# A change to a kernel

A Trainium2 kernel in raw Bass. Each change is traced through the code before it is run; then its result is given, and at the end why.

## The inputs

From the reference program:

~~~python
kernel_name = 'mk_lm_tower_d4_tok_ids512_r4_46eee4'
~~~

The reference program's inputs, by name, type and shape:

~~~text
x: int32 [2, 1024]
L0_tok_feature_table: float32 [121, 37]
L0_tok_special_embed: float32 [4, 128]
L0_tok_W1: float32 [37, 64]
L0_tok_b1: float32 [64]
L0_tok_W2: float32 [64, 128]
L0_tok_b2: float32 [128]
L0_attn_Wq: float32 [128, 128]
L0_attn_bq: float32 [128]
L0_attn_Wk: float32 [128, 128]
L0_attn_bk: float32 [128]
L0_attn_Wv: float32 [128, 128]
L0_attn_bv: float32 [128]
L0_ffn_fc1_w: float32 [512, 128]
L0_ffn_fc1_b: float32 [512]
L0_ffn_fc2_w: float32 [64, 512]
L0_ffn_fc2_b: float32 [64]
L1_attn_w_attn: float32 [128, 1544]
L1_attn_w_proj: float32 [512, 128]
L1_ffn_ln_g: float32 [128]
L1_ffn_ln_b: float32 [128]
L1_ffn_w_r: float32 [8, 128]
L1_ffn_b_r: float32 [8]
L1_ffn_W1: float32 [8, 128, 512]
L1_ffn_b1: float32 [8, 512]
L1_ffn_W2: float32 [8, 512, 128]
L1_ffn_b2: float32 [8, 128]
L2_attn_w_qkv: float32 [384, 128]
L2_attn_w_proj: float32 [128, 128]
L2_attn_b_proj: float32 [128]
L2_ffn_pos_w: float32 [128, 1, 3]
L2_ffn_pos_b: float32 [128]
L2_ffn_qkv_w: float32 [384, 128]
L2_ffn_qkv_b: float32 [384]
L2_ffn_wo_w: float32 [128, 128]
L2_ffn_wo_b: float32 [128]
L3_attn_Lambda_re: float32 [64]
L3_attn_Lambda_im: float32 [64]
L3_attn_B: float32 [64, 128, 2]
L3_attn_C: float32 [128, 64, 2]
L3_attn_D: float32 [128]
L3_attn_log_step: float32 [64]
L3_ffn_gate_w: float32 [128, 16]
L3_ffn_gate_b: float32 [16]
L3_ffn_shared_w1: float32 [128, 192]
L3_ffn_shared_b1: float32 [192]
L3_ffn_shared_w2: float32 [96, 128]
L3_ffn_shared_b2: float32 [128]
L3_ffn_shared_act: float32 [5]
L3_ffn_expert_w1: float32 [16, 128, 192]
L3_ffn_expert_b1: float32 [16, 192]
L3_ffn_expert_w2: float32 [16, 96, 128]
L3_ffn_expert_b2: float32 [16, 128]
L3_ffn_expert_act: float32 [16, 5]
~~~

## The kernel

This version passes the check below. Parts that the changes do not touch are left out, as marked.

~~~python
from contextlib import ExitStack
import numpy as np
import concourse.bass as bass
from concourse import mybir
F32 = mybir.dt.float32
I32 = mybir.dt.int32
ACT = mybir.ActivationFunctionType
ALU = mybir.AluOpType
AX = mybir.AxisListType
P = 128
D = 128
B = 2
S = 1024
N = B * S
TILES = N // P
CH = S // P
VOC = 121
EPS = 1e-5
BANK = 512
# ... lines 20 to 30 left out
class Core:
    pass
# ... lines 33 to 36 left out
RET_H, RET_D = 8, 64
CONST_COLS = {"ident": 128, "interp": 128, "pairmean": 128, "one": 128, "sel8": 8 * 128, "ropecos": S, "ropesin": S,
              "expand": 256, "pid": 1, "quarter": 4, "lower8": 64, "lower16": 256}
def constants():
    out = {}
    out["ident"] = np.eye(P, dtype=np.float32)
    half, pos = D // 2, np.linspace(0.0, 1.0, D, dtype=np.float32) * np.float32(D // 2 - 1)
# ... lines 44 to 49 left out
    pair = np.arange(D) // 2
# ... lines 51 to 69 left out
def layernorm(nc, m, name, src, dst, dstT, gain=None, shift=None):
    with ExitStack() as ctx:
# ... lines 72 to 75 left out
        chain, var_ready, pool_step, normed, turned = (sem(x) for x in ("chain", "var_ready", "pool_step", "normed", "turned"))
# ... lines 77 to 121 left out
def load_stage(nc, m, w):
    with ExitStack() as ctx:
# ... lines 124 to 136 left out
        turned, copied = sem("w_turned"), sem("w_copied")
# ... lines 138 to 191 left out
def stage_l0_tables(nc, m, w):
    with ExitStack() as ctx:
        def sb(name, shape, dt=F32):
            return ctx.enter_context(nc.sbuf_tensor(f"l0_{name}", shape, dt))
# ... lines 196 to 199 left out
        qT, kT, v = sb("qT", [P, VOC]), sb("kT", [P, VOC]), sb("v", [VOC, D + 1])
# ... lines 201 to 212 left out
        ps_s = ctx.enter_context(nc.psum_tensor("l0_ps_s", [P, BANK], F32))
# ... lines 214 to 290 left out
        def _(dve):
            steps = [0]
# ... lines 293 to 336 left out
def stage_l0_ffn(nc, m, w):
    NP = N // 2
    with ExitStack() as ctx:
        def sb(name, shape, dt=F32):
            return ctx.enter_context(nc.sbuf_tensor(f"l0f_{name}", shape, dt))
# ... lines 342 to 346 left out
        ps_s = ctx.enter_context(nc.psum_tensor("l0f_ps_s", [P, 2, BANK], F32))
        ps_h = ctx.enter_context(nc.psum_tensor("l0f_ps_h", [P, 2, BANK], F32))
        ps_c = ctx.enter_context(nc.psum_tensor("l0f_ps_c", [P, 2, BANK], F32))
        ps_o = ctx.enter_context(nc.psum_tensor("l0f_ps_o", [P, 2, BANK], F32))
        pairs_summed, pairs_copied = sem("pairs_summed"), sem("pairs_copied")
        hid_ready, hid_done, out_ready, out_done, dup = (sem(x) for x in ("hid_ready", "hid_done", "out_ready", "out_done", "dup"))
# ... lines 353 to 388 left out
        def _(act):
# ... lines 390 to 392 left out
            for i in range(8):
                b, c = i // 4, i % 4
                act.wait_ge(hid_ready, i + 1)
                act.activation(hid[:, c, b * BANK:(b + 1) * BANK], ps_h[:, i % 2, :], ACT.Gelu,
                               bias=m.fc1_b[:, c:c + 1]).then_inc(hid_done, 1)
# ... lines 398 to 416 left out
        def sb(name, shape, dt=F32):
            return ctx.enter_context(nc.sbuf_tensor(f"l1_{name}", shape, dt))
# ... lines 419 to 428 left out
def l1_gates(nc, m, r):
    with ExitStack() as ctx:
        def sb(name, shape, dt=F32):
            return ctx.enter_context(nc.sbuf_tensor(f"l1g_{name}", shape, dt))
# ... lines 433 to 490 left out
        def _(dve):
            steps = [0]
# ... lines 493 to 509 left out
            for b in range(B):
                lg = ps_g[0:RET_H, 2 * b:2 * b + 2, :].rearrange("p g n -> p (g n)")
                to = r.LT[0:RET_H, b * S:(b + 1) * S]
# ... lines 513 to 529 left out
def l1_heads(nc, m, r):
# ... lines 531 to 534 left out
    with ExitStack() as ctx:
        def sb(name, shape, dt=F32):
            return ctx.enter_context(nc.sbuf_tensor(f"l1h_{name}", shape, dt))
# ... lines 538 to 573 left out
        def _(pe):
# ... lines 575 to 578 left out
            with pe.Fori(0, B) as b:
                def rope(hp, n):
                    job, kind, half = 4 * hp + n, n // 2, n % 2
# ... lines 582 to 659 left out
        def _(dve):
            for signal in (a_used, b_used, k_ready, *wide_free, y_used, diag_ready):
                dve.sem_inc(signal, FROM)
            with dve.Fori(0, B) as b:
                def rope(hp, n):
                    job, half = 4 * hp + n, n % 2
# ... lines 666 to 681 left out
                def gap(h, _):
# ... lines 683 to 690 left out
                    dve.sem_inc(wide_free[job % 2], 1)
                def off(h, j):
# ... lines 693 to 697 left out
                    dve.tensor_tensor(sq[:, h % 2, OFF[j]:OFF[j] + width].rearrange("p (i t) -> p i t", t=P),
                                      wide[:, job % 2, 0:width].rearrange("p (i t) -> p i t", t=P),
                                      r.keyfade[:, bass.ds(b, 1), j, j + 1:CH, h].rearrange("p a i -> p (a i)").unsqueeze(2)
                                      .broadcast_to([P, CH - 1 - j, P]), ALU.mult).then_inc(scaled, 1)
                    dve.wait_ge(scaled, b * 7 * RET_H + 7 * h + j + 1)
                    dve.sem_inc(wide_free[job % 2], 1)
# ... lines 704 to 742 left out
        def _(act):
            with act.Fori(0, B) as b:
# ... lines 745 to 747 left out
                def diag(h, _):
# ... lines 749 to 753 left out
                    act.sem_inc(wide_free[job % 2], 1)
# ... lines 755 to 762 left out
                for g in range(CH // 2):
# ... lines 764 to 766 left out
                    act.activation(yT[:, g % 2, :, :].rearrange("p e n -> p (e n)"), wide[:, job % 2, :], ACT.Copy).then_inc(yT_ready, 1)
                    act.wait_ge(yT_ready, b * 4 + g + 1)
                    act.sem_inc(wide_free[job % 2], 1)
        @block.gpsimd
        def _(pool):
# ... lines 772 to 774 left out
            pool.sem_inc(q_ready, FROM)
# ... lines 776 to 795 left out
def router(nc, m, r, name, E, wrT, lower, extra):
    G = E + extra
    with ExitStack() as ctx:
        def sb(x, shape, dt=F32):
            return ctx.enter_context(nc.sbuf_tensor(f"{name}_{x}", shape, dt))
# ... lines 801 to 807 left out
        logits, exps, dve_step, turned, copied, biased, bias_used, b2_in = (
            sem(k) for k in ("logits", "exps", "dve_step", "turned", "copied", "biased", "bias_used", "b2_in"))
# ... lines 810 to 816 left out
        def _(pe):
# ... lines 818 to 822 left out
            ins.then_inc(logits, 1)
            pe.wait_ge(dve_step, 12)
            for t in range(TILES):
                ins = pe.transpose(ps_g[0:G, t // 4, (t % 4) * P:(t % 4 + 1) * P], r.gates[:, t, :], m.ident)
                if t % 4 == 3:
                    ins.then_inc(turned, 1)
# ... lines 829 to 838 left out
        def _(act):
            act.wait_ge(dve_step, 4)
            act.activation(r.gates[:, :, 0:E], lg[:, :, :], ACT.Exp).then_inc(exps, 1)
            for g in range(4):
                act.wait_ge(turned, g + 1)
                act.activation(gT[:, g * BANK:(g + 1) * BANK], ps_g[0:G, g, :], ACT.Copy).then_inc(copied, 1)
        @block.vector
        def _(dve):
            steps = [0]
            def link(ins):
                steps[0] += 1
                ins.then_inc(dve_step, 1)
                dve.wait_ge(dve_step, steps[0])
# ... lines 852 to 855 left out
            dve.wait_ge(logits, 1)
# ... lines 857 to 879 left out
def l1_experts(nc, m, r):
    E, UNITS = 8, 8
    with ExitStack() as ctx:
        def sb(name, shape, dt=F32):
            return ctx.enter_context(nc.sbuf_tensor(f"l1e_{name}", shape, dt))
# ... lines 885 to 894 left out
        def _(sp):
            with sp.Fori(0, E // 2) as it:
                for k in range(2):
                    e = it * 2 + k
                    sp.wait_ge(down_ready, FROM + it * UNITS)
                    sp.dma_start(w1[:, k, :], r.W1_dram[bass.ds(e, 1), :, :].rearrange("e p f -> p (e f)")).then_inc(slot_in[k], 16)
                    sp.dma_start(w2[:, k, :, :], r.W2_dram[bass.ds(e, 1), :, :].rearrange("e (c p) d -> p (e c) d", p=P)).then_inc(slot_in[k], 16)
# ... lines 902 to 904 left out
        def _(pe):
            pe.sem_inc(down_ready, FROM)
# ... lines 907 to 930 left out
        def _(act):
            act.sem_inc(hid_ready, FROM)
            act.activation(prime[:, :], m.pid, ACT.Gelu)
            with act.Fori(0, E // 2) as it:
                for u in range(UNITS):
                    act.wait_ge(down_ready, FROM + it * UNITS + max(u - 1, 0))
                    for c in range(4):
                        act.wait_ge(up_ready, it * 32 + 4 * u + c + 1)
                        act.activation(hid[:, u % 2, c, :], ps_u[:, c, :], ACT.Gelu, bias=b1[:, u // 4, c:c + 1]).then_inc(hid_ready, 1)
        @block.vector
        def _(dve):
            dve.sem_inc(down_used, FROM)
# ... lines 943 to 954 left out
        def sb(name, shape, dt=F32):
            return ctx.enter_context(nc.sbuf_tensor(f"l1f_{name}", shape, dt))
# ... lines 957 to 980 left out
def stage_l2_attn(nc, m, w):
    H, HW, ROLL, WIN = 8, 16, 32, 64
    with ExitStack() as ctx:
        def sb(name, shape, dt=F32):
            return ctx.enter_context(nc.sbuf_tensor(f"l2_{name}", shape, dt))
# ... lines 986 to 1001 left out
        oT = sb("oT", [P, S])
# ... lines 1003 to 1005 left out
        ps_t = ctx.enter_context(nc.psum_tensor("l2_ps_t", [P, BANK], F32))
        ps_g = ps_q[:, :, 0:2 * P].rearrange("p q (a n) -> p q a n", a=2)
        ps_o = ctx.enter_context(nc.psum_tensor("l2_ps_o", [P, BANK], F32))
        qkv_ready, qkv_in, qk_ready = (sem(x) for x in ("qkv_ready", "qkv_in", "qk_ready"))
        dve_step, exps, o_ready, o_turned, oT_in, moved, yT_in, out_ready, out_used = (
            sem(x) for x in ("dve_step", "exps", "o_ready", "o_turned", "oT_in", "moved", "yT_in", "out_ready", "out_used"))
# ... lines 1012 to 1014 left out
        def _(pe):
            pe.wait_ge(const_in, 32)
            for signal in (moved, out_ready, o_turned):
                pe.sem_inc(signal, FROM)
            for b in range(B):
                for g in range(2 * b, 2 * b + 2):
# ... lines 1021 to 1028 left out
                    pe.wait_ge(o_ready, FROM + g + 1)
                    if g >= 1:
                        pe.wait_ge(oT_in, g)
                    for t in range(4):
                        ins = pe.transpose(ps_t[:, t * P:(t + 1) * P], o[:, t, :], m.ident)
                    ins.then_inc(o_turned, 1)
                pe.wait_ge(oT_in, 2 * b + 2)
# ... lines 1036 to 1042 left out
                for g in range(2 * b, 2 * b + 2):
                    if g >= 1:
                        pe.wait_ge(out_used, g)
# ... lines 1046 to 1049 left out
                    ins.then_inc(out_ready, 1)
        @block.scalar
        def _(act):
            act.activation(prime[:, :], m.pid, ACT.Exp, scale=-1.0)
            with act.Fori(0, B) as b:
                for half in range(2):
                    g = b * 2 + half
                    act.wait_ge(qkv_ready, g + 1)
                    act.wait_ge(o_ready, FROM + g)
                    act.activation(qkv[:, :, :], ps_q[:, :, 0:3 * D], ACT.Copy).then_inc(qkv_in, 1)
                    act.wait_ge(dve_step, FROM + g * STEPS + 6)
                    act.activation(e[:, :, :, :], s[:, :, :, :], ACT.Exp, scale=float(HW) ** -0.5).then_inc(exps, 1)
                    act.wait_ge(o_turned, FROM + g + 1)
                    act.wait_ge(moved, FROM + b)
                    if half == 0:
                        act.activation(oT[:, S - ROLL:S], ps_t[:, 0:ROLL], ACT.Copy)
                        act.activation(oT[:, 0:BANK - ROLL], ps_t[:, ROLL:BANK], ACT.Copy).then_inc(oT_in, 1)
                    else:
                        act.activation(oT[:, BANK - ROLL:S - ROLL], ps_t[:, :], ACT.Copy).then_inc(oT_in, 1)
                act.wait_ge(moved, FROM + b + 1)
                act.wait_ge(out_ready, FROM + b * 2)
                of = ps_g.rearrange("p q a (k r) -> p q a k r", r=8)
                to = yT[:, ROLL:ROLL + S].rearrange("p (k h r) -> p k h r", h=H, r=8)
                for h in range(H):
                    act.activation(to[:, 0:15, h, :], of[:, h // 2, h % 2, 0:15, :], ACT.Copy)
                for half in range(2):
                    place = (to[:, 15, 0:4, :] if half == 0 else yT[:, 0:ROLL].rearrange("p (h r) -> p h r", r=8))
# ... lines 1077 to 1079 left out
        def _(pool):
            with pool.Fori(0, 2 * B) as g:
                pool.wait_ge(qkv_in, g + 1)
                for t in range(4):
                    pool.wait_ge(dve_step, FROM + g * STEPS + max(t - 1, 0))
                    q = qkv[:, t, 0:D].rearrange("p (h d) -> p h d", h=H).unsqueeze(2).broadcast_to([P, H, H, HW])
                    k = qkv[:, t, D:2 * D].rearrange("p (h d) -> p h d", h=H).unsqueeze(1).broadcast_to([P, H, H, HW])
                    pool.tensor_tensor(qk[:, t % 2, :, :, :], q, k, ALU.mult).then_inc(qk_ready, 1)
        @block.vector
        def _(dve):
            for signal in (o_ready, dve_step):
                dve.sem_inc(signal, FROM)
            with dve.Fori(0, B) as b:
                for half in range(2):
                    g = b * 2 + half
                    steps = [0]
                    def link(ins):
                        steps[0] += 1
                        ins.then_inc(dve_step, 1)
                        dve.wait_ge(dve_step, FROM + g * STEPS + steps[0])
# ... lines 1100 to 1104 left out
                    wide_mx = mx1.unsqueeze(2).broadcast_to([P, 4 * H, H])
# ... lines 1106 to 1111 left out
                    dve.wait_ge(o_turned, FROM + g)
                    for t in range(4):
                        a = e[:, t, :, :].unsqueeze(2).broadcast_to([P, H, HW, H])
                        v = qkv[:, t, 2 * D:3 * D].rearrange("p (g d) -> p d g", g=H).unsqueeze(1).broadcast_to([P, H, HW, H])
                        link(dve.tensor_tensor(av[:, t % 2, :, :, :], a, v, ALU.mult))
                        link(dve.tensor_reduce(o[:, t, :], av[:, t % 2, :, :, :].rearrange("p h d g -> p (h d) g"), AX.X, ALU.add))
                    dve.sem_inc(o_ready, 1)
                for half in range(2):
                    g = b * 2 + half
                    dve.wait_ge(out_ready, FROM + g + 1)
                    hh = m.h[:, bass.ds(g * 4, 4), :]
                    dve.tensor_tensor(hh, hh, ps_o[:, :].rearrange("p (t d) -> p t d", t=4), ALU.add).then_inc(out_used, 1)
TOPK = 16
TH, TW = 8, 16
def stage_l2_ffn(nc, m, w):
    layernorm(nc, m, "ln_l2f", m.h, m.xn, m.xnT)
    with ExitStack() as ctx:
        def sb(name, shape, dt=F32):
            return ctx.enter_context(nc.sbuf_tensor(f"t_{name}", shape, dt))
        r = Core()
        r.xc = sb("xc", [P, N])
        r.v = sb("v", [P, TILES, TH, TW + 1])
        r.wpad = sb("wpad", [P, 2, 2, P])
        r.bpad = sb("bpad", [P, 2, 2])
        r.wo_b = sb("wo_b", [1, D])
        topk_prepare(nc, m, r, w)
        topk_attend(nc, m, r)
def topk_prepare(nc, m, r, w):
    with ExitStack() as ctx:
        def sb(name, shape, dt=F32):
            return ctx.enter_context(nc.sbuf_tensor(f"tp_{name}", shape, dt))
# ... lines 1143 to 1151 left out
        def _(sp):
# ... lines 1153 to 1155 left out
            sp.dma_start(r.wo_b[:, :], row(w["L2_ffn_wo_b"])).then_inc(loaded, 16)
            sp.wait_ge(loaded, 64)
        @block.gpsimd
        def _(pool):
            pool.memset(r.v[:, :, :, TW:TW + 1], 1.0)
            pool.memset(r.wpad[:, :, :, :], 0.0).then_inc(pool_step, 1)
# ... lines 1162 to 1164 left out
            for kind in range(2):
                pool.tensor_copy(r.wpad[:, kind, :, :].rearrange("p g (h x) -> p (g h) x", x=32)[:, :, 0:TW],
                                 m.wqkv3[:, kind, :].rearrange("p (gh d) -> p gh d", d=TW)).then_inc(pool_step, 1)
                pool.tensor_copy(brow[:, kind, :, :].rearrange("p g (h x) -> p (g h) x", x=32)[:, :, 0:TW],
                                 qkvb[:, kind * D:(kind + 1) * D].rearrange("p (gh d) -> p gh d", d=TW)).then_inc(pool_step, 1)
        @block.tensor
        def _(pe):
            pe.wait_ge(pool_step, 6)
            for n in range(4):
                ins = pe.matmul(ps_b[:, n:n + 1], brow[0:1, n // 2, n % 2, :], m.one[0:1, 0:1], start=True, stop=True)
            ins.then_inc(b_ready, 1)
            pe.wait_ge(dve_step, 6)
            for t in range(TILES):
                if t >= 2:
                    pe.wait_ge(v_done, t - 1)
                pe.matmul(ps_v[:, t % 2, 0:D], r.xc[:, t * P:(t + 1) * P], m.wqkv3[:, 2, :], start=True, stop=False)
                pe.matmul(ps_v[:, t % 2, 0:D], m.one[0:1, :], qkvb[:, 2 * D:3 * D], start=False, stop=True).then_inc(v_ready, 1)
        @block.scalar
        def _(act):
            for t in range(TILES):
                act.wait_ge(v_ready, t + 1)
                act.activation(r.v[:, t, :, 0:TW], ps_v[:, t % 2, 0:D].rearrange("p (h d) -> p h d", h=TH), ACT.Copy).then_inc(v_done, 1)
        @block.vector
        def _(dve):
            steps = [0]
            def link(ins):
                steps[0] += 1
                ins.then_inc(dve_step, 1)
                dve.wait_ge(dve_step, steps[0])
            dve.wait_ge(loaded, 64)
            mid = posw[:, 1:2]
            link(dve.tensor_scalar(mid, mid, 1.0, None, ALU.add))
            link(dve.tensor_scalar(r.xc[:, :], m.xnT[:, :], mid, posb[:, 0:1], ALU.mult, ALU.add))
            for b in range(B):
                a, z = b * S, (b + 1) * S
                link(dve.scalar_tensor_tensor(r.xc[:, a + 1:z], m.xnT[:, a:z - 1], posw[:, 0:1], r.xc[:, a + 1:z], ALU.mult, ALU.add))
                link(dve.scalar_tensor_tensor(r.xc[:, a:z - 1], m.xnT[:, a + 1:z], posw[:, 2:3], r.xc[:, a:z - 1], ALU.mult, ALU.add))
            dve.wait_ge(b_ready, 1)
            dve.tensor_copy(r.bpad[:, :, :].rearrange("p a b -> p (a b)"), ps_b[:, 0:4])
def topk_attend(nc, m, r):
    SC = float(D) ** -0.5
    PAIR, FIRST, AHEAD = 2 * TH, 8, 3
    KEPT = 4
    nc.disable_value_cache = True
    with ExitStack() as ctx:
# ... lines 1210 to 1216 stand in the diff
        left = sb("left", [P, 4, S])
        ex = sb("ex", [P, 4, S])
        exT = sb("exT", [P, 2, CH, P])
        acc = sb("acc", [P, 2, P])
        rden, o, oT = sb("rden", [P, TH]), sb("o", [P, D]), sb("oT", [P, D])
        prime = sb("prime", [P, 1])
        ps_s = ctx.enter_context(nc.psum_tensor("ta_ps_s", [P, 2, S], F32))
        ps_t = ctx.enter_context(nc.psum_tensor("ta_ps_t", [P, S], F32))
        ps_o = ctx.enter_context(nc.psum_tensor("ta_ps_o", [P, BANK], F32))
        ps_p = ctx.enter_context(nc.psum_tensor("ta_ps_p", [P, BANK], F32))
        proj_ready, proj_done, q_in, v_in = sem("proj_ready"), sem("proj_done"), sem("q_in"), sem("v_in")
        max_done = [sem("first_max"), sem("second_max")]
        s_ready, s_free, first_out, left_ready, left_exp, kept, turned, exT_in = (
            sem(x) for x in ("s_ready", "s_free", "first_out", "left_ready", "left_exp", "kept", "turned", "exT_in"))
        acc_out, acc_turned = sem("acc_out"), sem("acc_turned")
# ... lines 1232 to 1407 stand in the diff
                    dve.wait_ge(rden_ready, tile + 1)
# ... lines 1409 to 1424 stand in the diff
        def sb(name, shape, dt=F32):
            return ctx.enter_context(nc.sbuf_tensor(f"l3_{name}", shape, dt))
        r = Core()
        r.B, r.C, r.D = sb("B", [ST, D, 2]), sb("C", [P, ST, 2]), sb("D", [P, 1])
        r.par = sb("par", [P, 3])
        r.w1, r.w2, r.v1, r.v2, r.dd = (sb(x, [P, P]) for x in ("w1", "w2", "v1", "v2", "dd"))
        r.cos, r.sin, r.fade = sb("cos", [P, S]), sb("sin", [P, S]), sb("fade", [P, 1])
        r.par_in = signals(nc, m, "l3_")("par_in")
        with nc.Block() as block:
            @block.sync
            def _(sp):
                for half in range(2):
                    for i, name in enumerate(("Lambda_re", "Lambda_im", "log_step")):
                        sp.dma_start(r.par[half * ST:(half + 1) * ST, i:i + 1], col(w["L3_attn_" + name]),
                                     allow_slow_non_contiguous=True).then_inc(r.par_in, 16)
                sp.dma_start(r.B[:, :, :], w["L3_attn_B"]).then_inc(r.par_in, 16)
                sp.dma_start(r.C[:, :, :], w["L3_attn_C"]).then_inc(r.par_in, 16)
                sp.dma_start(r.D[:, :], col(w["L3_attn_D"]), allow_slow_non_contiguous=True).then_inc(r.par_in, 16)
        r.n_par = 9 * 16
        layernorm(nc, m, "ln_l3a", m.h, m.xn, m.xnT)
        ssm_prepare(nc, m, r, ST)
        ssm_run(nc, m, r)
def ssm_prepare(nc, m, r, ST):
    with ExitStack() as ctx:
        def sb(name, shape, dt=F32):
            return ctx.enter_context(nc.sbuf_tensor(f"l3p_{name}", shape, dt))
        small = sb("small", [P, 32])
        names = ("step angle turns r half sh sr c s a b den t1 t2 gr gi magr pc ps").split()
        v = {name: small[:, i:i + 1] for i, name in enumerate(names)}
        power = sb("power", [P, 2, 12])
        tmp = sb("tmp", [P, 2, S // 2])
        bbar = sb("bbar", [ST, 2, D])
        tb = sb("tb", [ST, 2, D])
        x1, x2 = sb("x1", [P, 2, ST]), sb("x2", [P, 2, ST])
        ps_b = ctx.enter_context(nc.psum_tensor("l3p_ps_b", [P, BANK], F32))
        ps_c = ctx.enter_context(nc.psum_tensor("l3p_ps_c", [P, BANK], F32))
        sem = signals(nc, m, "l3p_")
        dve_step, act_step, outs, turned, x_ready = (sem(k) for k in ("dve_step", "act_step", "outs", "turned", "x_ready"))
        TWO_PI = 2.0 * np.pi
        TWO_PI_HI = 6.28125
        ROUND = 12582912.0
        PI_BELOW = 3.1415925
        block = ctx.enter_context(nc.Block())
        @block.scalar
        def _(act):
            act.wait_ge(r.par_in, r.n_par)
            act.activation(v["step"], r.par[:, 2:3], ACT.Exp).then_inc(act_step, 1)
            act.wait_ge(act_step, 1)
            act.activation(r.fade[:, :], r.par[:, 0:1], ACT.Exp, scale=v["step"]).then_inc(act_step, 1)
            act.wait_ge(dve_step, 7)
            act.activation(v["sr"], v["r"], ACT.Sin).then_inc(act_step, 1)
            act.activation(v["sh"], v["half"], ACT.Sin).then_inc(act_step, 1)
            act.wait_ge(turned, 1)
            act.activation(r.w1[:, :], ps_b[:, 0:P], ACT.Copy)
            act.activation(r.w2[:, 0:ST], ps_b[:, ST:2 * ST], ACT.Copy)
            act.activation(r.w2[:, ST:P], ps_b[:, 0:ST], ACT.Copy, scale=-1.0)
            act.activation(r.v1[:, :], ps_c[:, 0:P], ACT.Copy)
            act.activation(r.v2[:, :], ps_c[:, P:2 * P], ACT.Copy)
        @block.gpsimd
        def _(pool):
# ... lines 1485 to 1489 left out
            pool.tensor_scalar(r.dd[:, :], m.ident, r.D[:, 0:1], None, ALU.mult).then_inc(x_ready, 1)
        @block.tensor
        def _(pe):
            pe.wait_ge(x_ready, 1)
            pe.transpose(ps_c[:, 0:P], x1[:, :, :].rearrange("p a s -> p (a s)"), m.ident)
            pe.transpose(ps_c[:, P:2 * P], x2[:, :, :].rearrange("p a s -> p (a s)"), m.ident)
            pe.wait_ge(outs, 1)
            pe.transpose(ps_b[:, 0:ST], bbar[:, 0, :], m.ident[0:ST, 0:ST])
            pe.transpose(ps_b[:, ST:P], bbar[:, 1, :], m.ident[0:ST, 0:ST]).then_inc(turned, 1)
        @block.vector
        def _(dve):
            steps = [0]
            def link(ins):
                steps[0] += 1
                ins.then_inc(dve_step, 1)
                dve.wait_ge(dve_step, steps[0])
            re, im = r.par[:, 0:1], r.par[:, 1:2]
            dve.wait_ge(act_step, 1)
            link(dve.tensor_tensor(v["angle"], im, v["step"], ALU.mult))
# ... lines 1509 to 1513 left out
            link(dve.tensor_scalar(v["half"], v["r"], 0.5, None, ALU.mult))
# ... lines 1515 to 1547 left out
def ssm_run(nc, m, r):
    JOBS = N // BANK
    with ExitStack() as ctx:
        def sb(name, shape, dt=F32):
            return ctx.enter_context(nc.sbuf_tensor(f"l3r_{name}", shape, dt))
# ... lines 1553 to 1557 left out
        ps_o = ctx.enter_context(nc.psum_tensor("l3r_ps_o", [P, 2, BANK], F32))
        bu_ready, bu_used, z_ready, y_ready, u_ready, v_ready, out_ready, out_used = (
            sem(k) for k in ("bu_ready", "bu_used", "z_ready", "y_ready", "u_ready", "v_ready", "out_ready", "out_used"))
        block = ctx.enter_context(nc.Block())
        @block.tensor
        def _(pe):
# ... lines 1564 to 1569 left out
            for j in range(JOBS):
# ... lines 1571 to 1574 left out
                if j >= 2:
                    pe.wait_ge(out_used, j - 1)
# ... lines 1577 to 1581 left out
                ins.then_inc(out_ready, 1)
        @block.vector
        def _(dve):
            def add(j):
                dve.wait_ge(out_ready, j + 1)
                hh = m.h[:, 4 * j:4 * j + 4, :]
                dve.tensor_tensor(hh, hh, ps_o[:, j % 2, :].rearrange("p (t d) -> p t d", t=4), ALU.add).then_inc(out_used, 1)
            for j in range(JOBS):
# ... lines 1590 to 1600 left out
                if j >= 2:
                    dve.wait_ge(out_ready, j - 1)
# ... lines 1603 to 1607 left out
        def _(pool):
            for j in range(JOBS):
                k, c = j % 2, slice((j % 2) * BANK, (j % 2 + 1) * BANK)
                pool.wait_ge(y_ready, j + 1)
                if j >= 2:
                    pool.wait_ge(out_ready, j - 1)
                pool.tensor_tensor(v[:, k, :], y[:, j, :], r.sin[:, c], ALU.mult).then_inc(v_ready, 1)
L3_E, L3_I = 16, 96
def stage_l3_ffn(nc, m, w):
    G = L3_E + 1
    with ExitStack() as ctx:
        def sb(name, shape, dt=F32):
            return ctx.enter_context(nc.sbuf_tensor(f"l3f_{name}", shape, dt))
# ... lines 1621 to 1630 left out
        with nc.Block() as block:
            @block.sync
            def _(sp):
                sp.dma_start(r.gate_w[:, :], w["L3_ffn_gate_w"]).then_inc(r.s_router, 16)
                sp.dma_start(r.b_r[:, :], row(w["L3_ffn_gate_b"])).then_inc(r.s_router, 16)
                sp.dma_start(r.raw_act[:, 0:L3_E, :], w["L3_ffn_expert_act"].rearrange("(o e) a -> o e a", o=1)
                             .broadcast_to([P, L3_E, 5])).then_inc(r.s_par, 16)
                sp.dma_start(r.raw_act[:, L3_E, :], row(w["L3_ffn_shared_act"]).broadcast_to([P, 5])).then_inc(r.s_par, 16)
# ... lines 1639 to 1644 left out
def l3_expert_scalars(nc, m, r):
    G = L3_E + 1
    with ExitStack() as ctx:
        size, ex = (ctx.enter_context(nc.sbuf_tensor(f"l3s_{x}", [P, G, 2], F32)) for x in ("size", "ex"))
        ps = ctx.enter_context(nc.psum_tensor("l3s_ps", [P, BANK], F32))
        sem = signals(nc, m, "l3s_")
        turned, dve_step, act_step = (sem(x) for x in ("turned", "dve_step", "act_step"))
        block = ctx.enter_context(nc.Block())
        @block.tensor
        def _(pe):
# ... lines 1655 to 1658 left out
            ins.then_inc(turned, 1)
        @block.scalar
        def _(act):
            act.wait_ge(dve_step, 1)
            act.activation(ex[:, :, :], size[:, :, :], ACT.Exp, scale=-1.0).then_inc(act_step, 1)
            act.wait_ge(dve_step, 2)
            act.activation(ex[:, :, :], ex[:, :, :], ACT.Ln).then_inc(act_step, 1)
        @block.vector
        def _(dve):
            steps = [0]
            def link(ins):
                steps[0] += 1
                ins.then_inc(dve_step, 1)
                dve.wait_ge(dve_step, steps[0])
# ... lines 1673 to 1679 left out
            dve.wait_ge(turned, 1)
# ... lines 1681 to 1688 left out
def l3_experts(nc, m, r, w):
    G, GROUPS = L3_E + 1, 4
    UNITS = 2 * GROUPS
    LOOPS = L3_E // 2
    with ExitStack() as ctx:
        def sb(name, shape, dt=F32):
            return ctx.enter_context(nc.sbuf_tensor(f"l3e_{name}", shape, dt))
# ... lines 1696 to 1726 left out
        def _(pe):
# ... lines 1728 to 1746 left out
            for signal in (u_ready, down_ready):
                pe.sem_inc(signal, FROM)
# ... lines 1749 to 1758 left out
        def _(act):
            def unit(it, u):
# ... lines 1761 to 1763 left out
                if g == 0:
                    act.activation(limit[:, (u // GROUPS) % 2, :], r.u_limit[:, bass.ds(e, 1), :].rearrange("p a k -> p (a k)"),
                                   ACT.Copy).then_inc(limit_in, 1)
                act.activation(up_[:, g, :], ps_u[0:L3_I, u % 2, :], ACT.Identity, bias=r.u_bias[:, bass.ds(e, 1)]).then_inc(u_out, 1)
                act.wait_ge(g_clipped, n + 1)
                act.nop(nofuse=True)
                act.activation(sig[:, g, :], gate[:, g, :], ACT.Sigmoid, bias=r.ag_bias[:, bass.ds(e, 1)],
                               scale=r.raw_act[0:L3_I, bass.ds(e, 1), 0]).then_inc(sig_ready, 1)
# ... lines 1772 to 1793 left out
        def _(dve):
# ... lines 1795 to 1817 left out
            dve.sem_inc(down_free, 2)
# ... lines 1819 to 1833 left out
def tower_memory(nc, m, ctx):
    def sb(name, shape, dt=F32):
        return ctx.enter_context(nc.sbuf_tensor(name, shape, dt))
    m.consts = sb("consts", [P, sum(CONST_COLS.values())])
    at, part = 0, {}
# ... lines 1839 to 1841 left out
    m.ident, m.interp, m.pairmean, m.one, m.sel8 = (part[x] for x in ("ident", "interp", "pairmean", "one", "sel8"))
# ... lines 1843 to 1848 left out
    m.wqkv2, m.wproj2, m.wqkv3, m.wo = sb("wqkv2", [P, 3, D]), sb("wproj2", [P, D]), sb("wqkv3", [P, 3, D]), sb("wo", [P, D])
# ... lines 1850 to 1854 left out
    def sb(name, shape, dt=F32):
        return ctx.enter_context(nc.sbuf_tensor(name, shape, dt))
# ... lines 1857 to 1902 left out
~~~

## The check

Each version is built for the chip and then run in the instruction-level simulator with its race detector on. The run must end, and the outputs must be finite and agree with the reference within bounds. A version can fail by a data race, a semaphore race, a deadlock, NaN or inf, wrong values, a read of memory that it has not written, or a refusal by the build. The simulator fills memory that was never written with NaN and refuses most reads of bytes that still belong to an earlier tile.

## Change 1, to the kernel above

~~~diff
--- before.py
+++ after.py
@@ -1210,7 +1210,7 @@
         def sb(name, shape, dt=F32):
             return ctx.enter_context(nc.sbuf_tensor(f"ta_{name}", shape, dt))
         sem = signals(nc, m, "ta_")
-        qT, kT = sb("qT", [P, 2, S]), sb("kT", [P, 2, S])
+        qT, kT = sb("qT", [P, 2, N]), sb("kT", [P, 2, N])
         vseq = sb("vseq", [P, CH, TH, 2 * TW])
         qz = sb("qz", [P, 2, TH, P])
         top, ntop = sb("top", [P, 2, 2, 8]), sb("ntop", [P, 4])
@@ -1232,176 +1232,178 @@
         values_done, rden_ready, o_ready, o_turned, oT_in, out_ready, out_used = (
             sem(x) for x in ("values_done", "rden_ready", "o_ready", "o_turned", "oT_in", "out_ready", "out_used"))
         block = ctx.enter_context(nc.Block())
-        PAIRS = CH // 2
-        def sequence(eng, b, step):
-            def place(tp):
-                return eng.snap(b * (PAIRS * PAIR) + tp * PAIR), eng.snap(b * CH + tp * 2), tp * (2 * P)
-            item0, tile0, query0 = place(0)
+        PAIRS = TILES // 2
+        def place(eng, pair):
+            at = Core()
+            at.pair, at.item0, at.tile0 = pair, pair * PAIR, pair * 2
+            at.key0 = [(pair + k) // (PAIRS // B) * S for k in range(2)]
+            if not isinstance(pair, int):
+                at.item0, at.tile0 = eng.snap(at.item0), eng.snap(at.tile0)
+                if eng is nc.tensor:
+                    at.key0 = [eng.snap(x) for x in at.key0]
+            return at
+        def steps(eng, step):
             for i in range(FIRST):
-                step(item0, tile0, query0, i, False)
-            with eng.Fori(0, PAIRS - 1) as tp:
-                item0, tile0, query0 = place(tp)
+                step(place(eng, 0), i, False)
+            with eng.Fori(0, PAIRS - 1) as pair:
+                at = place(eng, pair)
                 for i in range(FIRST, PAIR + FIRST):
-                    step(item0, tile0, query0, i, False)
-            item0, tile0, query0 = place(PAIRS - 1)
+                    step(at, i, False)
             for i in range(FIRST, PAIR + FIRST):
-                step(item0, tile0, query0, i, True)
+                step(place(eng, PAIRS - 1), i, True)
         @block.tensor
         def _(pe):
-            with pe.Fori(0, B) as b:
-                def logits(item0, tile0, i):
-                    h, odd, n = i % TH, (i // TH) % 2, item0 + i
-                    grp = h // 4
+            def logits(at, i):
+                h, odd, n = i % TH, (i // TH) % 2, at.item0 + i
+                grp = h // 4
+                if h == 0:
+                    pe.wait_ge(q_in, at.tile0 + (i // TH + 1))
+                pe.wait_ge(s_free, n + 1)
+                for half in range(2):
+                    ins = pe.matmul(ps_s[:, i % 2, half * BANK:(half + 1) * BANK], qz[:, odd, h, :],
+                                    kT[:, grp, bass.ds(at.key0[i // PAIR] + half * BANK, BANK)], start=True, stop=True)
+                ins.then_inc(s_ready, 1)
+            def step(at, i, last):
+                h, n = i % TH, at.item0 + i
+                if i + AHEAD < PAIR or not last:
+                    logits(at, i + AHEAD)
+                if i >= TH and h == 1:
+                    tile = at.tile0 + (i // TH - 1)
+                    pe.wait_ge(acc_out, tile + 2)
+                    pe.wait_ge(out_used, tile + 1)
+                    for grp in range(2):
+                        ins = pe.transpose(ps_p[:, grp * P:(grp + 1) * P], acc[:, grp, :], m.ident)
+                    ins.then_inc(acc_turned, 1)
+                if i >= TH and h == 4:
+                    tile = at.tile0 + (i // TH - 1)
+                    pe.wait_ge(o_ready, tile + 1)
+                    pe.transpose(ps_p[:, 0:P], o[:, :], m.ident).then_inc(o_turned, 1)
+                if i >= TH and h == 5:
+                    tile = at.tile0 + (i // TH - 1)
+                    pe.wait_ge(oT_in, tile + 1)
+                    pe.matmul(ps_p[:, 0:P], oT[:, :], m.wo[:, :], start=True, stop=False)
+                    pe.matmul(ps_p[:, 0:P], m.one[0:1, :], r.wo_b[:, :], start=False, stop=True).then_inc(out_ready, 1)
+                if i < PAIR or not last:
+                    pe.wait_ge(kept, n + (KEPT + 1))
+                    for j in range(CH):
+                        ins = pe.transpose(ps_t[:, j * P:(j + 1) * P], ex[:, i % 4, j * P:(j + 1) * P], m.ident)
+                    ins.then_inc(turned, 1)
+                if i < PAIR or not last:
+                    pe.wait_ge(exT_in, n + 1)
+                    if i % PAIR == 0:
+                        pe.wait_ge(v_in, at.pair + (i // PAIR + 2))
                     if h == 0:
-                        pe.wait_ge(q_in, tile0 + (i // TH + 1))
-                    pe.wait_ge(s_free, n + 1)
-                    for half in range(2):
-                        ins = pe.matmul(ps_s[:, i % 2, half * BANK:(half + 1) * BANK], qz[:, odd, h, :],
-                                        kT[:, grp, half * BANK:(half + 1) * BANK], start=True, stop=True)
-                    ins.then_inc(s_ready, 1)
-                def step(item0, tile0, query0, i, last):
-                    h, n = i % TH, item0 + i
-                    if i + AHEAD < PAIR or not last:
-                        logits(item0, tile0, i + AHEAD)
-                    if i >= TH and h == 1:
-                        tile = tile0 + (i // TH - 1)
-                        pe.wait_ge(acc_out, tile + 2)
-                        pe.wait_ge(out_used, tile + 1)
-                        for grp in range(2):
-                            ins = pe.transpose(ps_p[:, grp * P:(grp + 1) * P], acc[:, grp, :], m.ident)
-                        ins.then_inc(acc_turned, 1)
-                    if i >= TH and h == 4:
-                        tile = tile0 + (i // TH - 1)
-                        pe.wait_ge(o_ready, tile + 1)
-                        pe.transpose(ps_p[:, 0:P], o[:, :], m.ident).then_inc(o_turned, 1)
-                    if i >= TH and h == 5:
-                        tile = tile0 + (i // TH - 1)
-                        pe.wait_ge(oT_in, tile + 1)
-                        pe.matmul(ps_p[:, 0:P], oT[:, :], m.wo[:, :], start=True, stop=False)
-                        pe.matmul(ps_p[:, 0:P], m.one[0:1, :], r.wo_b[:, :], start=False, stop=True).then_inc(out_ready, 1)
-                    if i < PAIR or not last:
-                        pe.wait_ge(kept, n + (KEPT + 1))
-                        for j in range(CH):
-                            ins = pe.transpose(ps_t[:, j * P:(j + 1) * P], ex[:, i % 4, j * P:(j + 1) * P], m.ident)
-                        ins.then_inc(turned, 1)
-                    if i < PAIR or not last:
-                        pe.wait_ge(exT_in, n + 1)
-                        if h == 0:
-                            pe.wait_ge(acc_out, tile0 + (i // TH + 1))
-                        a, grp = 32 * (h % 4), h // 4
-                        for j in range(CH):
-                            ins = pe.matmul(ps_o[a:a + 2 * TW, grp * P:(grp + 1) * P], vseq[:, j, h, :], exT[:, i % 2, j, :],
-                                            start=(j == 0), stop=(j == CH - 1))
-                        if h == TH - 1:
-                            ins.then_inc(values_done, 1)
-                pe.wait_ge(out_used, b * CH + 1)
-                for n in range(8):
-                    kind, grp, half = n // 4, (n // 2) % 2, n % 2
-                    pe.wait_ge(proj_done, b * 8 + (n + 1))
-                    pe.matmul(ps_p[:, :], r.wpad[:, kind, grp, :], r.xc[:, bass.ds(b * S + half * BANK, BANK)],
-                              start=True, stop=True).then_inc(proj_ready, 1)
-                pe.wait_ge(proj_done, b * 8 + 9)
-                pe.wait_ge(v_in, b + 2)
-                for i in range(AHEAD):
-                    logits(pe.snap(b * (PAIRS * PAIR)), pe.snap(b * CH), i)
-                sequence(pe, b, step)
+                        pe.wait_ge(acc_out, at.tile0 + (i // TH + 1))
+                    a, grp = 32 * (h % 4), h // 4
+                    for j in range(CH):
+                        ins = pe.matmul(ps_o[a:a + 2 * TW, grp * P:(grp + 1) * P], vseq[:, j, h, :], exT[:, i % 2, j, :],
+                                        start=(j == 0), stop=(j == CH - 1))
+                    if h == TH - 1:
+                        ins.then_inc(values_done, 1)
+            for n in range(4 * B * 2):
+                kind, grp, g = n // 8, (n // 4) % 2, n % 4
+                if n >= 4:
+                    pe.wait_ge(proj_done, n - 3)
+                pe.matmul(ps_s[:, (n // 2) % 2, (n % 2) * BANK:(n % 2 + 1) * BANK], r.wpad[:, kind, grp, :],
+                          r.xc[:, g * BANK:(g + 1) * BANK], start=True, stop=True).then_inc(proj_ready, 1)
+            pe.wait_ge(proj_done, 16)
+            for i in range(AHEAD):
+                logits(place(pe, 0), i)
+            steps(pe, step)
         @block.scalar
         def _(act):
-            def all_exp(item0, i):
-                act.wait_ge(first_out, item0 + (i + 1))
+            def fetch_values(tile):
+                act.activation(vseq[:, :, :, 0:TW + 1], r.v[:, bass.ds(tile, CH), :, :], ACT.Copy).then_inc(v_in, 1)
+            def all_exp(at, i):
+                act.wait_ge(first_out, at.item0 + (i + 1))
                 act.nop(nofuse=True)
                 act.activation(ex[:, i % 4, :], ps_s[:, i % 2, :], ACT.Exp, bias=ntop[:, i % 4:i % 4 + 1], scale=SC).then_inc(s_free, 1)
-            def turn(item0, i):
-                act.wait_ge(turned, item0 + (i + 1))
+            def turn(at, i):
+                act.wait_ge(turned, at.item0 + (i + 1))
                 act.activation(exT[:, i % 2, :, :].rearrange("p j q -> p (j q)"), ps_t[:, :], ACT.Copy).then_inc(exT_in, 1)
-            def step(item0, tile0, query0, i, last):
-                h, n = i % TH, item0 + i
+            def step(at, i, last):
+                h, n = i % TH, at.item0 + i
                 if i + 1 < PAIR or not last:
-                    all_exp(item0, i + 1)
+                    all_exp(at, i + 1)
                 if i < PAIR or not last:
                     act.wait_ge(left_ready, n + 1)
                     act.activation(left[:, i % 4, :], left[:, i % 4, :], ACT.Exp, bias=ntop[:, i % 4:i % 4 + 1], scale=SC).then_inc(left_exp, 1)
+                if i == PAIR and not last:
+                    act.wait_ge(values_done, at.tile0 + 2)
+                    act.nop(nofuse=True)
+                    fetch_values((at.pair + 1) // (PAIRS // B) * CH)
                 if i >= TH and h == 1:
-                    act.wait_ge(values_done, tile0 + i // TH)
+                    act.wait_ge(values_done, at.tile0 + i // TH)
                     act.activation(acc[:, :, :].rearrange("p g q -> p (g q)"), ps_o[:, 0:2 * P], ACT.Copy).then_inc(acc_out, 1)
                 if i >= TH and h == 5:
-                    act.wait_ge(o_turned, tile0 + i // TH)
+                    act.wait_ge(o_turned, at.tile0 + i // TH)
                     act.activation(oT[:, :], ps_p[:, 0:P], ACT.Copy).then_inc(oT_in, 1)
                 if 1 <= i <= PAIR or (i > PAIR and not last):
-                    turn(item0, i - 1)
+                    turn(at, i - 1)
             act.activation(prime[:, :], m.pid, ACT.Exp, scale=-1.0)
-            act.sem_inc(proj_done, 1)
             act.sem_inc(s_free, 2)
             act.sem_inc(acc_out, 1)
-            with act.Fori(0, B) as b:
-                for n in range(8):
-                    kind, grp, half = n // 4, (n // 2) % 2, n % 2
-                    act.wait_ge(proj_ready, b * 8 + n + 1)
-                    act.nop(nofuse=True)
-                    to = (qT, kT)[kind]
-                    act.activation(to[:, grp, half * BANK:(half + 1) * BANK], ps_p[:, :], ACT.Identity,
-                                   bias=r.bpad[:, kind, grp:grp + 1]).then_inc(proj_done, 1)
-                act.wait_ge(v_in, b + 1)
-                act.nop(nofuse=True)
-                act.activation(vseq[:, :, :, 0:TW + 1], r.v[:, bass.ds(b * CH, CH), :, :],
-                               ACT.Copy).then_inc(v_in, 1)
-                act.wait_ge(proj_done, b * 8 + 9)
-                all_exp(act.snap(b * (PAIRS * PAIR)), 0)
-                sequence(act, b, step)
+            for n in range(4 * B * 2):
+                kind, grp, g = n // 8, (n // 4) % 2, n % 4
+                act.wait_ge(proj_ready, n + 1)
+                act.activation((qT, kT)[kind][:, grp, g * BANK:(g + 1) * BANK], ps_s[:, (n // 2) % 2, (n % 2) * BANK:(n % 2 + 1) * BANK],
+                               ACT.Identity, bias=r.bpad[:, kind, grp:grp + 1]).then_inc(proj_done, 1)
+            act.wait_ge(v_in, 1)
+            fetch_values(0)
+            all_exp(place(act, 0), 0)
+            steps(act, step)
         @block.gpsimd
         def _(pool):
-            def query(tile_rel, query0):
+            def query(at, tile_rel):
                 for grp in range(2):
                     ins = pool.tensor_tensor(qz[:, tile_rel % 2, 4 * grp:4 * grp + 4, :],
-                                             qT[:, grp, bass.ds(query0 + tile_rel * P, P)].unsqueeze(1).broadcast_to([P, 4, P]),
+                                             qT[:, grp, bass.ds(at.pair * (2 * P) + tile_rel * P, P)].unsqueeze(1).broadcast_to([P, 4, P]),
                                              m.quarter.unsqueeze(2).broadcast_to([P, 4, P]), ALU.mult)
                 ins.then_inc(q_in, 1)
-            def step(item0, tile0, query0, i, last):
+            def step(at, i, last):
                 if i % TH == 3 and (i < TH or not last):
-                    query(i // TH + 1, query0)
+                    query(at, i // TH + 1)
                 if i < PAIR or not last:
-                    pool.wait_ge(left_exp, item0 + (i + 1))
+                    pool.wait_ge(left_exp, at.item0 + (i + 1))
                     pool.tensor_tensor(ex[:, i % 4, :], ex[:, i % 4, :], left[:, i % 4, :], ALU.subtract).then_inc(kept, 1)
             pool.memset(vseq[:, :, :, :], 0.0).then_inc(v_in, 1)
             pool.sem_inc(kept, KEPT)
-            with pool.Fori(0, B) as b:
-                pool.wait_ge(proj_done, b * 8 + 9)
-                pool.nop(nofuse=True)
-                query(0, 0)
-                sequence(pool, b, step)
+            pool.wait_ge(proj_done, 16)
+            query(place(pool, 0), 0)
+            steps(pool, step)
         @block.vector
         def _(dve):
-            def first_max(item0, i):
-                dve.wait_ge(s_ready, item0 + (i + 1))
+            def first_max(at, i):
+                dve.wait_ge(s_ready, at.item0 + (i + 1))
                 dve.nop(nofuse=True)
                 dve.max(top[:, i % 2, 0, :], ps_s[:, i % 2, :]).then_inc(max_done[0], 1)
-            def first_replace(item0, i):
-                dve.wait_ge(max_done[0], item0 + (i + 1))
+            def first_replace(at, i):
+                dve.wait_ge(max_done[0], at.item0 + (i + 1))
                 dve.tensor_scalar(ntop[:, i % 4:i % 4 + 1], top[:, i % 2, 0, 0:1], -SC, None, ALU.mult)
-                dve.wait_ge(kept, item0 + (i + 1))
+                dve.wait_ge(kept, at.item0 + (i + 1))
                 dve.nop(nofuse=True)
                 dve.match_replace(left[:, i % 4, :], top[:, i % 2, 0, :], ps_s[:, i % 2, :], -BIG).then_inc(first_out, 1)
-            def second_max(item0, i):
-                dve.wait_ge(first_out, item0 + (i + 1))
+            def second_max(at, i):
+                dve.wait_ge(first_out, at.item0 + (i + 1))
                 dve.nop(nofuse=True)
                 dve.max(top[:, i % 2, 1, :], left[:, i % 4, :]).then_inc(max_done[1], 1)
-            def second_replace(item0, i):
-                dve.wait_ge(max_done[1], item0 + (i + 1))
+            def second_replace(at, i):
+                dve.wait_ge(max_done[1], at.item0 + (i + 1))
                 dve.nop(nofuse=True)
                 dve.match_replace(left[:, i % 4, :], top[:, i % 2, 1, :], left[:, i % 4, :], -BIG).then_inc(left_ready, 1)
-            def step(item0, tile0, query0, i, last):
+            def step(at, i, last):
                 h = i % TH
                 more, here = i + 1 < PAIR or not last, i < PAIR or not last
                 if more:
-                    first_max(item0, i + 1)
+                    first_max(at, i + 1)
                 if here:
-                    second_max(item0, i)
+                    second_max(at, i)
                 if more:
-                    first_replace(item0, i + 1)
+                    first_replace(at, i + 1)
                 if here:
-                    second_replace(item0, i)
+                    second_replace(at, i)
                 if i >= TH and h == 3:
-                    tile = tile0 + (i // TH - 1)
+                    tile = at.tile0 + (i // TH - 1)
                     out = ps_p[:, 0:2 * P].rearrange("p (h d) -> p h d", h=TH)
                     dve.wait_ge(acc_turned, tile + 1)
                     dve.reciprocal(rden[:, :], out[:, :, TW]).then_inc(rden_ready, 1)
@@ -1409,16 +1411,14 @@
                     dve.tensor_tensor(o[:, :].rearrange("p (h d) -> p h d", h=TH), out[:, :, 0:TW],
                                       rden[:, :].unsqueeze(2).broadcast_to([P, TH, TW]), ALU.mult).then_inc(o_ready, 1)
                 if i >= TH and h == 7:
-                    tile = tile0 + (i // TH - 1)
+                    tile = at.tile0 + (i // TH - 1)
                     dve.wait_ge(out_ready, tile + 1)
                     hh = m.h[:, bass.ds(tile, 1), :]
                     dve.tensor_tensor(hh, hh, ps_p[:, 0:P].unsqueeze(1), ALU.add).then_inc(out_used, 1)
             dve.sem_inc(out_used, 1)
-            with dve.Fori(0, B) as b:
-                item0 = dve.snap(b * (PAIRS * PAIR))
-                first_max(item0, 0)
-                first_replace(item0, 0)
-                sequence(dve, b, step)
+            first_max(place(dve, 0), 0)
+            first_replace(place(dve, 0), 0)
+            steps(dve, step)
 def stage_l3_attn(nc, m, w):
     ST = 64
     with ExitStack() as ctx:
~~~

### Trace

1. The hunks in order.
 - Hunk 1: `qT`, `kT` grow from `[P, 2, S]` to `[P, 2, N]`, 8 KiB to 16 KiB a partition each.
 - Hunk 2, helpers: `PAIRS` becomes 8, the loop over `B` goes, `place` gives `item0`, `tile0`, `key0`, and `steps` runs a prologue, 7 trips and an epilogue.
 - Hunk 2, PE: `logits` reads `kT` at `at.key0`; a new `v_in` wait stands at `i % PAIR == 0`; 16 projections go through four half-slots of `ps_s` instead of `ps_p`.
 - Hunk 2, ScalarE: `fetch_values`, called once at the start and at `i == PAIR and not last` behind a `values_done` wait; `proj_done` loses its initial increment.
 - Hunk 2, GpSimd: `query` indexes `qT` by `at.pair * (2 * P)`; one wait for `proj_done` 16.
 - Hunks 2 and 3, VectorE: `at` replaces the three arguments; one prologue instead of one per batch.

2. Space. The growth is 16 KiB a partition. Allocations of the tower's persistent memory are left out in part, so the total cannot be formed.

3. Projections. Item `n` writes slot `(n // 2) % 2`, half `n % 2`, so `n = 4` reuses the bank of `n = 0`. Can the matmul land before ScalarE has copied it out? `pe.wait_ge(proj_done, n - 3)` asks for 1 at `n = 4` and 12 at `n = 15`, the count after the reading of item `n - 4`. ScalarE waits `proj_ready >= n + 1`. Each output is 512 fp32, one 2 KiB bank, which the Trainium skill's PSUM page gives as the limit for one matmul. `kind = n // 8`, `grp = (n // 4) % 2`, `g = n % 4` covers both tensors, both groups and all 2048 columns. The slots close.

4. Does attention touch `ps_s`, `qT` or `kT` too early? PE waits `proj_done` 16 before its first `logits`, and GpSimd before its first `query`. VectorE reaches `ps_s` only through `s_ready`. With no initial increment, 16 is exactly the number of copies, so this closes.

5. Indices. For pairs 0 to 3, `key0[0]` is 0; for 4 to 7 it is 1024. At trip `pair = 3`, `i + AHEAD` of 32 or more selects `key0[1]`, `(3 + 1) // 4 * 1024 = 1024`: correct. The epilogue has `pair = 7`, and its `logits` stop at `i + AHEAD = 31`, so `key0[1]` is unused there. Query columns reach `6 * 256 + 3 * 128 = 1920` in a trip and `7 * 256 + 128 = 1920` in the epilogue, plus 128, inside 2048. `fetch_values` starts at tile 0 or 8 and takes 8 of 16. Bounds close.

6. `v_in` counts. The memset gives 1 and `fetch_values(0)` gives 2. PE at `i = 0` asks `0 + 0 + 2 = 2`. In trip `pair`, `i = 32` asks `pair + 3`; the fetch of that trip brings the count to `pair + 3`. The numbers agree, provided each fetch can run.

7. Can the fetch run? ScalarE's step for `i = 32`, trip `pair = 0`, issues in this order:
 - `all_exp(at, 33)`, which needs `first_out` 34;
 - `act.wait_ge(left_ready, 33)` and the exponential of `left`;
 - `act.wait_ge(values_done, at.tile0 + 2)`, that is `values_done >= 2`;
 - the fetch;
 - at the end of the step, `if 1 <= i <= PAIR or ...: turn(at, i - 1)`, that is `turn(at, 31)`.
 The question is whether `values_done` can be 2 before `turn(31)`.

8. The increments of `values_done` all come from PE's `if h == TH - 1: ins.then_inc(values_done, 1)`. In pair 0 that means items 15 and 31, so the value 2 is reached by the last value matmul of item 31. No `sem_inc` primes `values_done`: ScalarE primes `s_free` and `acc_out`, PE primes nothing in this block, GpSimd primes `kept`, VectorE primes `out_used`.

9. PE reaches those matmuls only after `pe.wait_ge(exT_in, n + 1)` with `n = 31`, that is `exT_in >= 32`. The only increment of `exT_in` is in `turn`, one a call, and nothing primes it. ScalarE has run `turn(0)` at step 1 up to `turn(30)` at step 31, which is 31 increments. The thirty-second is `turn(31)`, behind the blocked wait in ScalarE's own program.

 So ScalarE waits for `values_done` 2 from PE, PE waits for `exT_in` 32 from ScalarE, and the needed instruction follows ScalarE's wait. The Trainium skill's PSUM page gives the ScalarE queue as strict FIFO, and the kernel's wait is placed in program order, so `turn(31)` cannot overtake it.

10. Is the wait perhaps met with slack elsewhere? The neighbouring `values_done` wait at `h == 1` serves as a comparison. At `i = 17` it asks `tile0 + 1 = 1`, needing item 15, whose `turn(15)` ran at step 16. At `i = 33` it asks 2, needing `turn(31)` from step 32, already issued. That one is placed a step later and is consistent. The new wait asks the same value one step earlier, before the turn of the same step.

11. Does the run get as far as step 32?
 - PE at `i = 31` first issues `logits(34)`, which needs `s_free >= 35`: 2 primed plus 33 exponentials, the last being `all_exp(32)` at ScalarE step 31. Met.
 - Its `q_in` wait for tile 2 is at `i = 29` (`logits` of 32), `q_in >= 3`; GpSimd issues `query` 2 at its step 19. Met.
 - `kept >= 31 + 5 = 36` needs 32 subtractions and so `left_exp` 32, from ScalarE step 31. Met.
 - ScalarE step 32 needs `left_ready` 33 and `first_out` 34. `first_out` 34 rests on logits of item 33, issued at PE step 30, and on `kept >= 34`, given with 4 primed. `left_ready` 33 follows on VectorE.
 - At `i = 17` PE's output path asks `acc_out` 2 (1 primed plus one copy) and `out_used` 1 (primed). Met. VectorE steps 19 and 23 take tile 0's results and finish.

12. Is an earlier fault visible? `ps_p` no longer takes projections, so its users are the output transposes and the projection by `wo`, ordered by `acc_turned`, `o_ready`, `o_turned`, `oT_in`, `out_ready` and `out_used`. The first `vseq` copy follows the memset through `v_in` 1, and the first value matmul follows the copy through `v_in` 2. No new unordered access appears before step 32. Lowering of `//` on a loop variable is not printed and is not judged.

13. Forecast. The one certain fault is the circular wait in the first trip: `values_done` 2 against `exT_in` 32, the same on every schedule. The batch-independent position of the fetch means it blocks at pair 0, before any wrong value can leave the stage. A hang is expected.

Verdict before the run: it deadlocks (chance of passing: 3 in 100).

### Result

The version deadlocked.

~~~text
DeadlockException: Deadlock detected!
simulate(): machine quiescent with 38 timeline(s) still parked — deadlock:
  Core 0: PE waits for ACT, ACT waits for PE.
  The program has branches, so an instruction said to be still to come may never run.
  Core 0: PE is stuck at I-7178 (Matmult, kernel.py:1299): ta_exT_in (Sem144) is 15 a
~~~

## Trying a fix

The message, cut after `ta_exT_in (Sem144) is 15 a`, has PE holding at a Matmult on `exT_in` and ScalarE waiting for PE. Steps 7 to 9 name this circle, but their counts need correction: `PAIR` is `2 * TH`, which is 16. Items 7 and 15 increment `values_done`. Item 15's value matmuls ask `exT_in` 16, while `turn(0)` to `turn(14)` have given 15. In trip 0, ScalarE at `i == PAIR` waits for `values_done` 2 before `turn(at, 15)` at the end of that step. The added `act.wait_ge(values_done, at.tile0 + 2)` set this off. A repair can issue `turn(15)` first and keep the wait, which protects `vseq` from being overwritten while item 15 still reads it. Moving the fetch to the end of the same step does both. No other printed wait shows the slip.

~~~diff
--- before.py
+++ after.py
@@ -1329,8 +1329,4 @@
                     act.wait_ge(left_ready, n + 1)
                     act.activation(left[:, i % 4, :], left[:, i % 4, :], ACT.Exp, bias=ntop[:, i % 4:i % 4 + 1], scale=SC).then_inc(left_exp, 1)
-                if i == PAIR and not last:
-                    act.wait_ge(values_done, at.tile0 + 2)
-                    act.nop(nofuse=True)
-                    fetch_values((at.pair + 1) // (PAIRS // B) * CH)
                 if i >= TH and h == 1:
                     act.wait_ge(values_done, at.tile0 + i // TH)
@@ -1341,4 +1337,8 @@
                 if 1 <= i <= PAIR or (i > PAIR and not last):
                     turn(at, i - 1)
+                if i == PAIR and not last:
+                    act.wait_ge(values_done, at.tile0 + 2)
+                    act.nop(nofuse=True)
+                    fetch_values((at.pair + 1) // (PAIRS // B) * CH)
             act.activation(prime[:, :], m.pid, ACT.Exp, scale=-1.0)
             act.sem_inc(s_free, 2)
~~~

`turn(15)` gives `exT_in` 16, item 15 brings `values_done` to 2, and the fetch brings `v_in` to `pair + 3` before item 16's value matmuls. PE needs nothing else from ScalarE for item 15: `all_exp(16)` and the exponentials of `left` it needs precede. The epilogue fetches nothing and asks nothing. What remains open is whether the division in the fetch's and the keys' dynamic offsets gives tile 8 and column 1024 from pair 4 on. A pass is likely. Chance of passing: 86 in 100.

The patched version passed the check.

The run confirms that the first trip gets past the fetch and that outputs agree, so the dynamic offsets hold too (not run on a chip). The patch cures the fault: the wait stays, behind the turn it depends on. The fetch now starts after `turn(15)`. It could also follow the accumulator copy at `i = 17`, where ScalarE already waits for the same `values_done` count (not run).

## Why change 1 failed

The deciding rule comes from the code: a semaphore wait holds the later instructions of its own engine, and the needed increment stands later there. Before the change the `vseq` copy stood at the head of each batch, after the previous batch's epilogue had issued its last turn and had passed its own `values_done` wait. The Trainium skill's PSUM page calls the ScalarE queue strict FIFO, so a chip would hang too (not run).

The trace in hindsight. The forecast was right. Steps 7 to 9 decided it, with the right cycle, but on `TH` 16 and `PAIR` 32 where the code gives 8 and 16.
- Step 5, "32 or more": 16; "stop at `i + AHEAD = 31`": 15; "`7 * 256 + 128 = 1920` in the epilogue": the epilogue calls no `query`.
- Step 6, "`i = 32`": 16.
- Step 7, "`first_out` 34", "`left_ready, 33`", "`turn(31)`": 18, 17, `turn(15)`; its "`i = 32`" and "`all_exp(at, 33)`" are 16 and 17.
- Step 8, "items 15 and 31": 7 and 15.
- Step 9, "`n = 31`", "`exT_in >= 32`", "31 increments": 15, 16 and 15. Its last turn issued is `turn(14)` at step 15, and the sixteenth increment is `turn(15)`'s.
- Step 10, "At `i = 17` it asks `tile0 + 1 = 1`": that is `i = 9`, on item 7; `i = 17` asks 2, and there is no `i = 33`.
- Step 11, "`logits(34)`", "`kept >= 31 + 5 = 36`": `logits(18)`, 20. `logits(18)` needs `s_free` 19, from 17 exponentials ending with `all_exp(16)` at step 15; the 20 needs 16 subtractions and `left_exp` 16, also from step 15; "`kept >= 34`" is 18. The `q_in` wait is at `i = 13` and `query` 2 at GpSimd's step 11, not 29 and 19; ScalarE step 16 needs `left_ready` 17 and `first_out` 18, with logits of item 17 from PE step 14; PE's output path asks `acc_out` 2 at `i = 9`, not 17, and VectorE takes tile 0's results at steps 11 and 15, not 19 and 23.
- Step 12, "before step 32": 16.
- Step 13, "`exT_in` 32": 16.

The patched version's pass settles the space (2) and `//` (12) doubts.

To carry over. When a wait for another engine's count is added or moved, check that the waiting engine has already issued every instruction of its own that the other engine needs, directly or through a third, to reach that count. Read the loop constants from their definitions.
